# A change to a kernel

A Trainium2 kernel in Tile for eight cores. Each change is traced through the code before it is run; then its result is given, and at the end why.

## The inputs

From the reference program:

~~~python
kernel_name = 'mk_macaron_d1_jaxref_r2_6da5e8'
~~~

The reference program's inputs, by name, type and shape, before any split over the cores:

~~~text
L0_attn_x: bfloat16 [8, 1024, 512]
L0_attn_Wq: bfloat16 [512, 512]
L0_attn_bq: bfloat16 [512]
L0_attn_Wk: bfloat16 [512, 512]
L0_attn_bk: bfloat16 [512]
L0_attn_Wv: bfloat16 [512, 512]
L0_attn_bv: bfloat16 [512]
L0_attn_Wo: bfloat16 [512, 512]
L0_attn_bo: bfloat16 [512]
L0_ffn_w_router: bfloat16 [512, 32]
L0_ffn_w_gate: bfloat16 [32, 512, 512]
L0_ffn_w_up: bfloat16 [32, 512, 512]
L0_ffn_w_down: bfloat16 [32, 512, 512]
~~~

## The kernel

This version passes the check below.

~~~python
import numpy as np
import concourse.bass as bass
import concourse.tile as tile
from concourse import mybir, replica_groups
from concourse.replica_groups import CoreAddress
F32 = mybir.dt.float32
F16 = mybir.dt.float16
BF16 = mybir.dt.bfloat16
I32 = mybir.dt.int32
U32 = mybir.dt.uint32
ALU = mybir.AluOpType
ACT = mybir.ActivationFunctionType
AX = mybir.AxisListType
GROUPS = [list(range(8))]
T, D, E, C = 8192, 512, 32, 320
MS = 108
CS = 3 * MS
EPS = 1e-5
def input_shard_spec():
    ax = ("core_a", "core_b", "hbm")
    return {
        "L0_ffn_w_gate": (ax, None, None),
        "L0_ffn_w_up": (ax, None, None),
        "L0_ffn_w_down": (ax, None, None),
    }
def _consts():
    p = np.arange(128)
    j = np.arange(8)
    c = np.arange(CS)
    slot = (c % MS) * 3 + c // MS
    slot = np.where(slot < C, slot, -1)
    e = np.arange(E)
    f32 = np.concatenate(
        [
            np.tile(e - 64.0, (128, 1)),
            np.tile((e % 4) * 8 * CS + (e // 4) * CS, (128, 1)),
        ],
        1,
    ).astype(np.float32)
    tid1 = np.repeat(j[None, :] * 128 + p[:, None] + 1, E, axis=1)
    tid2 = np.repeat((j // 2)[None, :] * 256 + p[:, None] * 2 + (j % 2)[None, :] + 1, E, axis=1)
    perm = np.where((p[None, :] % 32 < 16) & (p[:, None] == p[None, :] + 16), -1.0, 0.0)
    perm = perm + ((p[None, :] % 32 >= 16) & (p[:, None] == p[None, :] - 16))
    f16 = np.concatenate(
        [
            (p[:, None] < p[None, :]),
            np.ones((128, 128)),
            np.eye(128),
            np.tile(slot, (128, 1)),
            tid1,
            tid2,
            np.tile(e - 64.0, (128, 8)),
            perm,
        ],
        1,
    ).astype(np.float16)
    r, a = p[:32] // 4, p[:32] % 4
    s4 = (a[:, None] == np.arange(4)[None, :]).astype(np.float16)
    sel = np.concatenate([s4, s4 * (1024.0 * r[:, None])], 1).astype(np.float16)
    mask = np.repeat((np.arange(8)[None, :] < np.arange(8)[:, None])[:, :, None], 128, 2)
    inv = 1.0 / 10000.0 ** (np.arange(0, 32, 2, dtype=np.float32) / 32)
    fr = np.arange(1024, dtype=np.float32)[None, :] * inv[:, None]
    ang = np.tile(fr, (8, 1))
    rope = np.stack([np.cos(ang), np.sin(ang)], 1).astype(np.float16)
    return f32, f16, sel, mask.astype(np.float16), rope
def kernel(tc, ins, outs):
    nc = tc.nc
    from contextlib import ExitStack
    x_in = ins["L0_attn_x"]
    xflat = x_in.rearrange("b t d -> (b t) d") if hasattr(x_in, "rearrange") else x_in[:, :, :].rearrange("b t d -> (b t) d")
    out = outs[0]
    pid = nc.partition_id()
    cf32, cf16, csel, cmask, crope = _consts()
    import ml_dtypes
    with ExitStack() as st:
        cp = st.enter_context(tc.tile_pool(name="const", bufs=1))
        wp = st.enter_context(tc.tile_pool(name="wts", bufs=1))
        big = st.enter_context(tc.tile_pool(name="big", bufs=1))
        xpool = st.enter_context(tc.tile_pool(name="xpool", bufs=1))
        lnp = st.enter_context(tc.tile_pool(name="lnp", bufs=3))
        x0 = big.tile([128, 8, D], BF16, name="x0")
        for h in range(2):
            nc.sync.dma_start(
                out=x0[:, 4 * h : 4 * h + 4, :],
                in_=x_in[bass.ds(pid, 1), 512 * h : 512 * h + 512, :].rearrange("b (j p) d -> p (b j) d", p=128),
            )
        kf16 = cp.tile([128, cf16.shape[1]], F16, name="kf16")
        nc.scalar.dma_start(out=kf16[:], in_=nc.inline_tensor(cf16, name="kf16c")[:, :])
        wr = cp.tile([128, 4, E], BF16, name="wr")
        nc.scalar.dma_start(out=wr[:], in_=ins["L0_ffn_w_router"][:, :].rearrange("(k p) e -> p k e", p=128))
        kf32 = cp.tile([128, 64], F32, name="kf32")
        nc.scalar.dma_start(out=kf32[:], in_=nc.inline_tensor(cf32, name="kf32c")[:, :])
        ksel = cp.tile([32, 8], F16, name="ksel")
        nc.scalar.dma_start(out=ksel[:], in_=nc.inline_tensor(csel, name="kselc")[:, :])
        kmask = cp.tile([8, 128], F16, name="kmask")
        nc.sync.dma_start(
            out=kmask[:],
            in_=nc.inline_tensor(cmask, name="kmaskc")[bass.ds(pid, 1), :, :].rearrange("b r p -> (b r) p"),
        )
        U, ones, ident = kf16[:, 0:128], kf16[:, 128:256], kf16[:, 256:384]
        slotc = kf16[:, 384 : 384 + CS]
        tids = [kf16[:, 384 + CS + 256 * i : 384 + CS + 256 * (i + 1)] for i in range(2)]
        o = 384 + CS + 512
        eio = kf16[:, o : o + 256].rearrange("p (j e) -> p j e", e=E)
        perm = kf16[:, o + 256 : o + 384]
        rbase = kf32[:, 32:64].unsqueeze(1).to_broadcast([128, 8, 32])
        wg = wp.tile([128, 4, 4, D], BF16, name="wg")
        wu = wp.tile([128, 4, 4, D], BF16, name="wu")
        wd = wp.tile([128, 4, 4, D], BF16, name="wd")
        def load_expert(a, w, n):
            return nc.sync.dma_start(
                out=w[:, a, :, :], in_=ins[f"L0_ffn_w_{n}"][a, :, :].rearrange("(k p) f -> p k f", p=128)
            )
        for a in range(3):
            for w, n in ((wg, "gate"), (wu, "up"), (wd, "down")):
                load_expert(a, w, n)
        wnat = xpool.tile([128, 4, 4, D], BF16, name="x2")
        identb = cp.tile([128, 128], BF16, name="identb")
        bqk = cp.tile([128, 3, 4], BF16, name="bqk")
        brow = cp.tile([128, 2, D], BF16, name="brow")
        cossin = cp.tile([128, 2, 1024], F16, name="cossin")
        bqkf = cp.tile([128, 3, 4], F32, name="bqkf")
        epst = cp.tile([128, 1], F32, name="epst")
        nc.vector.memset(epst[:], EPS)
        wT = {n: wp.tile([128, 4, D], BF16, name=f"wT{n}") for n in ("q", "k", "v", "o")}
        def wait_for(load, after):
            tc.add_manual_dep(
                load.ins,
                after.ins.name,
                mybir.DependencyInfo(mybir.DependencyClass.Sync, mybir.DependencyReason.DATA),
                reason="stays behind what is more urgent",
            )
        def load_between(after):
            for w, n in ((wg, "gate"), (wu, "up")):
                wait_for(load_expert(3, w, n), after)
        def late_loads(after):
            loads = [load_expert(3, wd, "down")]
            for i, n in enumerate(("q", "k", "v", "o")):
                loads.append(
                    nc.sync.dma_start(
                        out=wnat[:, i, :, :], in_=ins[f"L0_attn_W{n}"][:, :].rearrange("(k p) d -> p k d", p=128)
                    )
                )
            loads.append(
                nc.sync.dma_start(
                    out=identb[:],
                    in_=nc.inline_tensor(np.eye(128).astype(ml_dtypes.bfloat16), name="identbc")[:, :],
                )
            )
            loads.append(nc.sync.dma_start(out=cossin[:], in_=nc.inline_tensor(crope, name="ropec")[:, :, :]))
            loads.append(
                nc.sync.dma_start(out=brow[:, 1, :], in_=ins["L0_attn_bo"][:].unsqueeze(0).to_broadcast([128, D]))
            )
            for i, n in enumerate(("bq", "bk", "bv")):
                loads.append(
                    nc.sync.dma_start(out=bqk[:, i, :], in_=ins[f"L0_attn_{n}"][:].rearrange("(k p) -> p k", p=128))
                )
            for load in loads:
                wait_for(load, after)
        def prep_weights(pp):
            for i, n in enumerate(("v", "k", "q", "o")):
                for kd in range(4):
                    pt = pp.tile([128, D], BF16, name="ptr")
                    for ko in range(4):
                        nc.tensor.transpose(
                            pt[:, 128 * ko : 128 * ko + 128],
                            wnat[:, "qkvo".index(n), ko, 128 * kd : 128 * kd + 128],
                            identb[:],
                        )
                    eng = nc.vector.tensor_copy if kd % 2 else nc.scalar.copy
                    eng(out=wT[n][:, kd, :], in_=pt[:])
            nc.vector.tensor_copy(out=bqkf[:], in_=bqk[:])
        def stats(src, n, rows, tagp):
            st6 = lnp.tile([128, n, 6], F32, name=f"st6{tagp}")
            mv = lnp.tile([128, n, 2], F32, name=f"mv{tagp}")
            for i in range(n):
                nc.vector.bn_stats(out=st6[:rows, i, :], in_=src(i))
            for i in range(n):
                nc.vector.bn_aggr(out=mv[:rows, i, :], in_=st6[:rows, i, :])
            return mv
        def rstd_act(mv, n, rows, tagp):
            y = lnp.tile([128, n], F32, name=f"ly{tagp}")
            nc.scalar.activation(out=y[:rows], in_=mv[:rows, :, 1], func=ACT.Sqrt, bias=epst[:rows, 0:1], scale=1.0)
            nc.vector.reciprocal(out=y[:rows], in_=y[:rows])
            return y
        def rstd_dve(mv, n, rows, tagp):
            v = lnp.tile([128, n], F32, name=f"lv{tagp}")
            y = lnp.tile([128, n], F32, name=f"ly{tagp}")
            t = lnp.tile([128, n], F32, name=f"lt{tagp}")
            w = lnp.tile([128, n], F32, name=f"lw{tagp}")
            nc.vector.tensor_scalar(out=v[:rows], in0=mv[:rows, :, 1], scalar1=EPS, scalar2=None, op0=ALU.add)
            nc.vector.tensor_scalar(
                out=w[:rows], in0=mv[:rows, :, 1], scalar1=EPS, scalar2=-0.5, op0=ALU.add, op1=ALU.mult
            )
            nc.vector.tensor_scalar(
                out=y[:rows].bitcast(I32),
                in0=v[:rows].bitcast(I32),
                scalar1=-0.5,
                scalar2=1597463007.0,
                op0=ALU.mult,
                op1=ALU.add,
            )
            for _ in range(3):
                nc.vector.tensor_tensor(out=t[:rows], in0=y[:rows], in1=y[:rows], op=ALU.mult)
                nc.vector.tensor_tensor(out=t[:rows], in0=t[:rows], in1=w[:rows], op=ALU.mult)
                nc.vector.scalar_tensor_tensor(
                    out=y[:rows], in0=t[:rows], scalar=1.5, in1=y[:rows], op0=ALU.add, op1=ALU.mult
                )
            return y
        def norm_dve(src, dst, n, rows, mv, y):
            for i in range(n):
                nc.vector.tensor_scalar(
                    out=dst(i),
                    in0=src(i),
                    scalar1=mv[:rows, i, 0:1],
                    scalar2=y[:rows, i : i + 1],
                    op0=ALU.subtract,
                    op1=ALU.mult,
                )
        def norm_act(src, dst, n, rows, mv, y, tagp):
            nb = lnp.tile([128, n], F32, name=f"nb{tagp}")
            nc.vector.scalar_tensor_tensor(
                out=nb[:rows], in0=mv[:rows, :, 0], scalar=-1.0, in1=y[:rows], op0=ALU.mult, op1=ALU.mult
            )
            for i in range(n):
                nc.scalar.activation(
                    out=dst(i),
                    in_=src(i),
                    func=ACT.Identity,
                    bias=nb[:rows, i : i + 1],
                    scale=y[:rows, i : i + 1],
                )
        def transpose_tiles(pp, src, n, rows, dst, col):
            for i in range(n):
                pt = pp.tile([128, 4, 128], F16, name="ptr")
                for k in range(4):
                    nc.tensor.transpose(
                        pt[:, k, :rows], src[:rows, i, 128 * k : 128 * k + 128], ident[:rows, :rows]
                    )
                eng = nc.scalar.copy if i % 2 == 0 else nc.vector.tensor_copy
                eng(out=dst[:, :, col(i) : col(i) + rows], in_=pt[:, :, :rows])
        ytab = [nc.dram_tensor(f"ytab{l}", [4 * 8 * CS, D], BF16) for l in range(2)]
        xall = nc.dram_tensor("xall", [T, D], F16)
        mg = st.enter_context(tc.tile_pool(name="mg", bufs=1))
        class Route:
            def __init__(self, l):
                self.l = l
                self.m = mg.tile([128, 8], F32, name="mx")
                self.eq = mg.tile([128, 8, E], F16, name="eq")
                self.idx = mg.tile([128, 8], F16, name="idx")
                self.OH = mg.tile([128, 8, E], F16, name="OH")
                self.cnt = mg.tile([1, E], F16, name="cnt")
                self.call = mg.tile([8, E], F16, name="call")
            def run(self, lg, pc):
                self.lg = lg
                nc.vector.tensor_reduce(out=self.m[:], in_=lg, axis=AX.X, op=ALU.max)
                self.mb = self.m[:].unsqueeze(2).to_broadcast([128, 8, E])
                nc.vector.tensor_tensor(out=self.eq[:], in0=lg, in1=self.mb, op=ALU.is_equal)
                nc.vector.tensor_tensor(out=self.eq[:], in0=self.eq[:], in1=eio, op=ALU.mult)
                nc.vector.tensor_reduce(out=self.idx[:], in_=self.eq[:], axis=AX.X, op=ALU.min)
                nc.vector.tensor_tensor(
                    out=self.OH[:], in0=eio, in1=self.idx[:].unsqueeze(2).to_broadcast([128, 8, E]), op=ALU.is_equal
                )
                for j in range(8):
                    nc.tensor.matmul(
                        pc[0:1, 0:E], lhsT=ones[:, 0:1], rhs=self.OH[:, j, :], start=(j == 0), stop=(j == 7)
                    )
                nc.vector.tensor_copy(out=self.cnt[:], in_=pc[0:1, 0:E])
                gather_small(self.call, self.cnt)
        def gather_small(dst, src):
            with tc.collective(replica_groups=GROUPS, shared_outs=[dst[:]], sems=1) as cc:
                inc = cc.remote_dma_broadcast_einops(
                    dst[:], src[:], remote_sem=cc.sems[0], repeat="R p f -> S (R p) f"
                )
                cc.wait_inc(cc.sems[0], inc, acquire=[dst[:]])
        def moe(l, rt, logits, gather_src, counted, extra, between, tail):
            with ExitStack() as ms:
                sp = ms.enter_context(tc.tile_pool(name=f"m{l}", bufs=1))
                hp = ms.enter_context(tc.tile_pool(name=f"h{l}", bufs=2))
                pp = ms.enter_context(
                    tc.tile_pool(name=f"mp{l}", bufs=2, space=bass.MemoryType.PSUM, reuse_waits="tile")
                )
                def bank(name):
                    return pp.tile([128, 512], F32, name=name)
                if logits is not None:
                    rt.run(logits(sp, pp, bank), bank("up"))
                lg, mb, OH, call = rt.lg, rt.mb, rt.OH, rt.call
                OHf = OH[:].rearrange("p j e -> p (j e)")
                prb = bank("yp")
                pr = prb[:, 0:256]
                nc.tensor.matmul(pr, lhsT=U, rhs=OHf, start=True, stop=False)
                for s in range(1, 8):
                    nc.tensor.matmul(
                        prb[:, s * E : 256], lhsT=ones, rhs=OHf[:, : (8 - s) * E], start=False, stop=False
                    )
                counted(
                    nc.tensor.matmul(
                        pr,
                        lhsT=kmask[:],
                        rhs=call[:].unsqueeze(1).to_broadcast([8, 8, E]),
                        start=False,
                        stop=True,
                    )
                )
                LT = sp.tile([128, 8, E], F16, name=f"LT{l}")
                nc.vector.tensor_tensor(
                    out=LT[:], in0=OH[:], in1=tids[l].rearrange("p (j e) -> p j e", e=E), op=ALU.mult
                )
                t2 = sp.tile([128, 8, E], F32, name=f"t2{l}")
                nc.vector.tensor_tensor(
                    out=t2[:], in0=pr.rearrange("p (j e) -> p j e", e=E), in1=OH[:], op=ALU.mult
                )
                pos = sp.tile([128, 8], F32, name=f"pos{l}")
                nc.vector.tensor_reduce(out=pos[:], in_=t2[:], axis=AX.X, op=ALU.add)
                OP = sp.tile([128, 8, CS], F16, name=f"OP{l}")
                ptab = bank("up")
                for j in range(8):
                    nc.vector.tensor_scalar(
                        out=OP[:, j, :], in0=slotc, scalar1=pos[:, j : j + 1], scalar2=None, op0=ALU.is_equal
                    )
                    nc.tensor.matmul(
                        ptab[0:32, 0:CS], lhsT=LT[:, j, :], rhs=OP[:, j, :], start=(j == 0), stop=(j == 7)
                    )
                tab = sp.tile([32, CS], F16, name=f"tab{l}")
                nc.vector.tensor_copy(out=tab[:], in_=ptab[0:32, 0:CS])
                tin = sp.tile([32, CS], F16, name=f"tin{l}")
                with tc.collective(replica_groups=GROUPS, shared_outs=[tin[:]], sems=1) as cc:
                    inc = cc.remote_dma_broadcast_einops(
                        tin[:], tab[:], remote_sem=cc.sems[0], rearrange="R (S a) f -> S (R a) f"
                    )
                    cc.wait_inc(cc.sems[0], inc, acquire=[tin[:]])
                ind = sp.tile([32, CS], F16, name=f"ind{l}")
                nc.vector.tensor_scalar(out=ind[:], in0=tin[:], scalar1=1.0, scalar2=None, op0=ALU.min)
                pib = bank("yp")
                pidx = pib[:, 0:12].rearrange("p (i a) -> p i a", a=4)
                for i in range(3):
                    cols = slice(i * MS, (i + 1) * MS)
                    nc.tensor.matmul(pidx[:MS, i, :], lhsT=tin[:, cols], rhs=ksel[:, 0:4], start=True, stop=False)
                    nc.tensor.matmul(pidx[:MS, i, :], lhsT=ind[:, cols], rhs=ksel[:, 4:8], start=False, stop=True)
                gi = sp.tile([128, 3, 4], I32, name=f"gi{l}")
                nc.vector.tensor_scalar(
                    out=gi[:MS], in0=pidx[:MS], scalar1=-1.0, scalar2=0.0, op0=ALU.add, op1=ALU.max
                )
                xg = sp.tile([128, 12, D], gather_src.dtype, name=f"xg{l}")
                for a in range(4):
                    for i in range(3):
                        last = nc.gpsimd.indirect_dma_start(
                            out=xg[:MS, 3 * a + i, :],
                            out_offset=None,
                            in_=gather_src,
                            in_offset=bass.IndirectOffsetOnAxis(ap=gi[:MS, i, a : a + 1], axis=0),
                        )
                with tc.issue_after(last.ins):
                    extra(hp, last)
                L = sp.tile([128, 8, E], F32, name=f"L{l}")
                nc.vector.tensor_tensor(out=L[:], in0=lg, in1=mb, op=ALU.subtract)
                gate = mg.tile([128, 8], F32, name="gate")
                acc = sp.tile([128, 8], F32, name=f"acc{l}")
                nc.vector.tensor_scalar(
                    out=acc[:], in0=pos[:], scalar1=float(C), scalar2=0.5, op0=ALU.is_lt, op1=ALU.mult
                )
                nc.vector.tensor_tensor(out=t2[:], in0=OH[:], in1=rbase, op=ALU.mult)
                rowf = sp.tile([128, 8], F32, name=f"rowf{l}")
                nc.vector.tensor_reduce(out=rowf[:], in_=t2[:], axis=AX.X, op=ALU.add)
                posc = sp.tile([128, 8], F32, name=f"posc{l}")
                nc.vector.tensor_scalar(
                    out=posc[:], in0=pos[:], scalar1=float(C - 1), scalar2=None, op0=ALU.min
                )
                nc.vector.tensor_tensor(out=rowf[:], in0=rowf[:], in1=posc[:], op=ALU.add)
                rowi = mg.tile([128, 8], I32, name="rowi")
                nc.vector.tensor_copy(out=rowi[:], in_=rowf[:])
                nc.scalar.activation(out=L[:], in_=L[:], func=ACT.Exp)
                nc.vector.tensor_reduce(out=gate[:], in_=L[:], axis=AX.X, op=ALU.add)
                nc.vector.reciprocal(out=gate[:], in_=gate[:])
                nc.vector.tensor_tensor(out=gate[:], in0=gate[:], in1=acc[:], op=ALU.mult)
                yt = ytab[l][:, :].rearrange("(a r p i) d -> a r p (i d)", a=4, r=8, i=3)
                yv = [yt[a] for a in range(4)]
                arrivals = []
                with tc.collective(replica_groups=GROUPS, shared_outs=list(yv), sems=5) as cc:
                    for a in range(4):
                        if l == 0:
                            xgn = hp.tile([128, 3, D], F16, name="xgn")
                            src = lambda i: xg[:MS, 3 * a + i, :]
                            dst = lambda i: xgn[:MS, i, :]
                            mv = stats(src, 3, MS, "g")
                            y = (rstd_act if a < 2 else rstd_dve)(mv, 3, MS, "g")
                            norm_dve(src, dst, 3, MS, mv, y)
                        else:
                            xgn = xg[:, 3 * a : 3 * a + 3, :]
                        xT = hp.tile([128, 4, CS], F16, name="xT")
                        transpose_tiles(pp, xgn, 3, MS, xT, lambda i: MS * i)
                        for i0, i1 in ((0, 3),) if a < 3 else ((0, 2), (2, 3)):
                            cols = slice(MS * i0, MS * i1)
                            nc_ = MS * (i1 - i0)
                            hT = hp.tile([128, 4, CS], BF16, name="hT")
                            for mf in range(4):
                                gp = bank("gp")
                                up = bank("up")
                                for w, ps in ((wg, gp), (wu, up)):
                                    for k in range(4):
                                        nc.tensor.matmul(
                                            ps[:, 0:nc_],
                                            lhsT=w[:, a, k, 128 * mf : 128 * mf + 128],
                                            rhs=xT[:, k, cols],
                                            start=(k == 0),
                                            stop=(k == 3),
                                        )
                                sg = hp.tile([128, CS], BF16, name="sg")
                                nc.scalar.activation(out=sg[:, 0:nc_], in_=gp[:, 0:nc_], func=ACT.Silu)
                                nc.vector.tensor_tensor(
                                    out=hT[:, mf, 0:nc_], in0=up[:, 0:nc_], in1=sg[:, 0:nc_], op=ALU.mult
                                )
                            yS = hp.tile([128, 3, D], BF16, name="yS")
                            for i in range(i1 - i0):
                                yp = bank("yp")
                                for k in range(4):
                                    lastmm = nc.tensor.matmul(
                                        yp[:MS],
                                        lhsT=hT[:, k, i * MS : (i + 1) * MS],
                                        rhs=wd[:, a, k, :],
                                        start=(k == 0),
                                        stop=(k == 3),
                                    )
                                eng = nc.vector.tensor_copy if i % 2 else nc.scalar.copy
                                lastev = eng(out=yS[:MS, i, :], in_=yp[:MS])
                            ysrc = yS[:MS, 0 : i1 - i0, :].rearrange("p i d -> p (i d)")
                            ydst = yv[a][:, :, D * i0 : D * i1]
                            inc = cc.remote_dma_broadcast_einops(
                                ydst, ysrc, remote_sem=cc.sems[len(arrivals)], repeat="R p f -> S R p f"
                            )
                            arrivals.append((inc, ydst))
                            if a < 3:
                                between(hp, a, lastev)
                    for n, (inc, ydst) in enumerate(arrivals):
                        cc.wait_inc(cc.sems[n], inc, acquire=[ydst])
                with tc.issue_after(lastmm.ins), tc.issue_after(lastev.ins):
                    tail(pp)
            return gate, rowi
        def gather_y(l, gy, rowi, j):
            return nc.gpsimd.indirect_dma_start(
                out=gy[:, j, :],
                out_offset=None,
                in_=ytab[l][:, :],
                in_offset=bass.IndirectOffsetOnAxis(ap=rowi[:, j : j + 1], axis=0),
            )
        x1 = big.tile([128, 8, D], F32, name="x1")
        xn = big.tile([128, 8, D], F16, name="xn")
        def logits0(sp, pp, bank):
            for h in range(2):
                src = lambda i: x0[:, 4 * h + i, :]
                dst = lambda i: xn[:, 4 * h + i, :]
                mv = stats(src, 4, 128, f"a{h}")
                y = rstd_act(mv, 4, 128, f"a{h}")
                if h == 0:
                    norm_act(src, dst, 4, 128, mv, y, "a")
                else:
                    norm_dve(src, dst, 4, 128, mv, y)
            xnT = sp.tile([128, 4, 1024], F16, name="xnT")
            lg = bank("gp")[:, 0:256].rearrange("p (j e) -> p j e", e=E)
            transpose_tiles(pp, xn, 8, 128, xnT, lambda i: 128 * i)
            for j in range(8):
                for k in range(4):
                    nc.tensor.matmul(
                        lg[:, j, :],
                        lhsT=xnT[:, k, 128 * j : 128 * j + 128],
                        rhs=wr[:, k, :],
                        start=(k == 0),
                        stop=(k == 3),
                    )
            return lg
        def add_half_norm(hp, dst, src, js):
            halves = []
            for j in js:
                xh = hp.tile([128, D], F16, name="xh")
                halves.append(
                    nc.gpsimd.tensor_scalar(out=xh[:], in0=xn[:, j, :], scalar1=0.5, scalar2=None, op0=ALU.mult)
                )
                nc.gpsimd.tensor_tensor(out=dst[:, j, :], in0=xh[:], in1=src[:, j, :], op=ALU.add)
            return halves
        def between0(hp, a, after):
            for half in add_half_norm(hp, x1, x0, range(3 * a, min(3 * a + 3, 8))):
                wait_for(half, after)
        def tail0(pp):
            prep_weights(pp)
            dummy = lnp.tile([128, 1], F32, name="dummy")
            nc.scalar.activation(out=dummy[:], in_=epst[:], func=ACT.Sqrt)
        gate, rowi = moe(0, Route(0), logits0, xflat, load_between, lambda hp, i: late_loads(i), between0, tail0)
        gy = mg.tile([128, 8, D], BF16, name="gy")
        xa = big.tile([128, 8, D], F16, name="x0")
        PEO = {mybir.EngineType.PE, mybir.EngineType.Activation}
        xav = xall[:, :].rearrange("(r q p j) d -> q r p (j d)", r=8, q=4, p=128)
        sc = 1.0 / float(np.sqrt(32.0))
        x2 = xpool.tile([128, 8, D], F32, name="x2")
        lgS = big.tile([128, 8, E], F32, name="lgS")
        with ExitStack() as as_:
            ap_ = as_.enter_context(tc.tile_pool(name="att", bufs=1, reuse_waits="tile"))
            wk = as_.enter_context(tc.tile_pool(name="attw", bufs=2, reuse_waits="tile"))
            xaT = ap_.tile([128, 4, 1024], F16, name="xaT")
            qT = ap_.tile([128, 4, 1024], F16, name="qT")
            kT = ap_.tile([128, 4, 1024], F16, name="kT")
            v = ap_.tile([128, 8, D], F16, name="v")
            oT = ap_.tile([128, 4, 1024], F16, name="oT")
            cneg = ap_.tile([128, 1], F32, name="cneg")
            def qk(n, dst, bi, g, h, psm, names, on_dve):
                cs = slice(512 * h, 512 * h + 512)
                pm = psm.tile([128, 512], F32, name=names[0])
                for k in range(4):
                    nc.tensor.matmul(
                        pm[:],
                        lhsT=wT[n][:, k, 128 * g : 128 * g + 128],
                        rhs=xaT[:, k, cs],
                        start=(k == 0),
                        stop=(k == 3),
                    )
                q0 = wk.tile([128, 512], F16, name="q0")
                bias = bqkf[:, bi, g : g + 1]
                if on_dve:
                    nc.vector.tensor_scalar(out=q0[:], in0=pm[:], scalar1=bias, scalar2=None, op0=ALU.add)
                else:
                    nc.scalar.activation(out=q0[:], in_=pm[:], func=ACT.Identity, bias=bias, scale=1.0)
                yield
                pr = psm.tile([128, 512], F32, name=names[1])
                nc.tensor.matmul(pr[:], lhsT=perm, rhs=q0[:], start=True, stop=True)
                ta = wk.tile([128, 512], F16, name="ta")
                tb = wk.tile([128, 512], F16, name="tb")
                nc.gpsimd.tensor_tensor(out=ta[:], in0=q0[:], in1=cossin[:, 0, cs], op=ALU.mult)
                nc.vector.tensor_tensor(out=tb[:], in0=pr[:], in1=cossin[:, 1, cs], op=ALU.mult)
                nc.vector.tensor_tensor(out=dst[:, g, cs], in0=ta[:], in1=tb[:], op=ALU.add)
                yield
            with tc.tile_pool(name="pq1", bufs=2, space=bass.MemoryType.PSUM, reuse_waits="tile") as pp:
                mvs, rss, pms = {}, {}, {}
                for j in range(8):
                    gather_y(0, gy, rowi, j)
                with tc.manual_schedule(engines=PEO | {mybir.EngineType.DVE}):
                    for jj in range(12):
                        if jj < 8:
                            j = jj
                            nc.vector.scalar_tensor_tensor(
                                out=x1[:, j, :],
                                in0=gy[:, j, :],
                                scalar=gate[:, j : j + 1],
                                in1=x1[:, j, :],
                                op0=ALU.mult,
                                op1=ALU.add,
                            )
                            mvs[j] = stats(lambda i: x1[:, j, :], 1, 128, "b")
                            y = rss[j] = lnp.tile([128, 1], F32, name="lyb")
                            nc.scalar.activation(
                                out=y[:], in_=mvs[j][:, :, 1], func=ACT.Sqrt, bias=epst[:, 0:1], scale=1.0
                            )
                        if 1 <= jj < 9:
                            j = jj - 1
                            nc.vector.reciprocal(out=rss[j][:], in_=rss[j][:])
                            norm_act(
                                lambda i: x1[:, j, :], lambda i: xa[:, j, :], 1, 128, mvs[j], rss[j], "b"
                            )
                        if 2 <= jj < 10:
                            j = jj - 2
                            transpose_tiles(pp, xa[:, j : j + 1, :], 1, 128, xaT, lambda i: 128 * j)
                        if 3 <= jj < 11:
                            j = jj - 3
                            pms[j] = pm = pp.tile([128, 512], F32, name="pm")
                            for k in range(4):
                                nc.tensor.matmul(
                                    pm[:],
                                    lhsT=xaT[:, k, 128 * j : 128 * j + 128],
                                    rhs=wT["v"][:, k, :],
                                    start=(k == 0),
                                    stop=(k == 3),
                                )
                        if jj >= 4:
                            j = jj - 4
                            (nc.scalar.copy if j % 2 else nc.vector.tensor_copy)(out=v[:, j, :], in_=pms[j][:])
                for u in [("k", kT, 1, 0, 0), ("k", kT, 1, 0, 1), ("q", qT, 0, 0, 0), ("q", qT, 0, 0, 1)]:
                    for _ in qk(*u, pp, ("pm", "pr"), False):
                        pass
                m4 = ap_.tile([128, 4], F32, name="m4")
                for hd in range(4):
                    ps = pp.tile([128, 512], F32, name="smp")
                    nc.tensor.matmul(
                        ps[:],
                        lhsT=qT[32 * hd : 32 * hd + 32, 0, 0:1024:8],
                        rhs=kT[32 * hd : 32 * hd + 32, 0, 0:1024:2],
                        start=True,
                        stop=True,
                        tile_position=(32 * hd, 0),
                    )
                    nc.vector.tensor_reduce(out=m4[:, hd : hd + 1], in_=ps[:], axis=AX.X, op=ALU.max)
                m1 = ap_.tile([128, 1], F32, name="m1")
                nc.vector.tensor_reduce(out=m1[:], in_=m4[:], axis=AX.X, op=ALU.add)
                m1h = ap_.tile([128, 1], F16, name="m1h")
                nc.vector.tensor_scalar(out=m1h[:], in0=m1[:], scalar1=-1.35 * sc / 512.0, scalar2=None, op0=ALU.mult)
                pcn = pp.tile([128, 512], F32, name="smp")
                nc.tensor.matmul(pcn[:, 0:1], lhsT=ones, rhs=m1h[:], start=True, stop=True)
                nc.vector.tensor_copy(out=cneg[:], in_=pcn[:, 0:1])
                for j in range(8):
                    nc.gpsimd.tensor_tensor(out=x1[:, j, :], in0=x1[:, j, :], in1=brow[:, 1, :], op=ALU.add)
            xnT2 = ap_.tile([128, 4, 256], F16, name="xnT2")
            smax = ap_.tile([128, 16], F32, name="smax")
            smin = ap_.tile([128, 16], F32, name="smin")
            def send_xn(qc):
                with tc.collective(replica_groups=GROUPS, shared_outs=[xav[qc]], sems=1) as cc:
                    inc = cc.remote_dma_broadcast_einops(
                        xav[qc],
                        xn[:, 2 * qc : 2 * qc + 2, :].rearrange("p j d -> p (j d)"),
                        remote_sem=cc.sems[0],
                        repeat="R p f -> S R p f",
                    )
                    cc.wait_inc(cc.sems[0], inc, acquire=[xav[qc]])
            def token_tail(pss, psm, qc):
                js = (2 * qc, 2 * qc + 1)
                for j in js:
                    if qc == 3 and j == js[1]:
                        po = pss.tile([128, 2, 2, 256], F32, name="s2")[:].rearrange("p a b c -> p (a b c)")[:, 0:D]
                    else:
                        po = psm.tile([128, D], F32, name="misc")[:]
                    for g in range(4):
                        nc.tensor.matmul(
                            po,
                            lhsT=oT[:, g, 128 * j : 128 * j + 128],
                            rhs=wT["o"][:, g, :],
                            start=(g == 0),
                            stop=(g == 3),
                        )
                        yield
                    nc.vector.tensor_tensor(out=x2[:, j, :], in0=x1[:, j, :], in1=po, op=ALU.add)
                src = lambda i: x2[:, js[i], :]
                mv = stats(src, 2, 128, "c")
                y = (rstd_act if qc == 3 else rstd_dve)(mv, 2, 128, "c")
                norm_dve(src, lambda i: xn[:, js[i], :], 2, 128, mv, y)
                if qc == 3:
                    return
                send_xn(qc)
                for _ in range(3):
                    yield
                for _ in token_logits(psm, qc):
                    yield
            def token_logits(psm, qc):
                js = (2 * qc, 2 * qc + 1)
                pt = psm.tile([128, 4, 2, 128], F16, name="misc")
                for i, j in enumerate(js):
                    for k in range(4):
                        nc.tensor.transpose(pt[:, k, i, :], xn[:, j, 128 * k : 128 * k + 128], ident)
                nc.vector.tensor_copy(out=xnT2[:].rearrange("p k (i c) -> p k i c", i=2), in_=pt[:])
                yield
                yield
                pl = psm.tile([128, 2, E], F32, name="misc")
                for i, j in enumerate(js):
                    for k in range(4):
                        nc.tensor.matmul(
                            pl[:, i, :],
                            lhsT=xnT2[:, k, 128 * i : 128 * i + 128],
                            rhs=wr[:, k, :],
                            start=(k == 0),
                            stop=(k == 3),
                        )
                nc.vector.tensor_copy(out=lgS[:, js[0] : js[1] + 1, :], in_=pl[:])
                if qc < 3:
                    add_half_norm(wk, x2, x2, js)
                yield
            zero = ap_.tile([128, 1], F32, name="zero")
            nc.vector.memset(zero[:], 0.0)
            fl = ap_.tile([128, 4], F32, name="fl")
            flh = ap_.tile([128, 1], F16, name="flh")
            fls = ap_.tile([1, 1], F16, name="fls")
            fla = ap_.tile([1, 8], F16, name="fla")
            fli = ap_.tile([1, 1], I32, name="fli")
            def extremes(avs, u):
                nc.vector.tensor_reduce(out=smax[:, u : u + 1], in_=avs[:, 1, :], axis=AX.X, op=ALU.max)
                nc.vector.tensor_reduce(out=smin[:, u : u + 1], in_=avs[:, 1, :], axis=AX.X, op=ALU.min)
            def send_flag(psm):
                nc.vector.tensor_reduce(out=fl[:, 0:1], in_=smax[:], axis=AX.X, op=ALU.max)
                nc.vector.tensor_reduce(out=fl[:, 1:2], in_=smin[:], axis=AX.X, op=ALU.min)
                nc.vector.tensor_scalar(out=fl[:, 2:3], in0=fl[:, 0:1], scalar1=1e33, scalar2=None, op0=ALU.is_lt)
                nc.vector.scalar_tensor_tensor(
                    out=flh[:], in0=fl[:, 1:2], scalar=1e-32, in1=fl[:, 2:3], op0=ALU.is_gt, op1=ALU.mult
                )
                pf = psm.tile([128, 512], F32, name="av")
                nc.tensor.matmul(pf[0:1, 0:1], lhsT=ones[:, 0:1], rhs=flh[:], start=True, stop=True)
                nc.vector.tensor_copy(out=fls[:], in_=pf[0:1, 0:1])
                with tc.collective(replica_groups=GROUPS, shared_outs=[fla[:]], sems=1) as cc:
                    inc = cc.remote_dma_broadcast_einops(
                        fla[:], fls[:], remote_sem=cc.sems[0], repeat="R p f -> S p (R f)"
                    )
                    cc.wait_inc(cc.sems[0], inc, acquire=[fla[:]])
                with nc.allow_low_precision(reason="counts up to 1024"):
                    nc.vector.tensor_reduce(out=fli[:], in_=fla[:], axis=AX.X, op=ALU.add)
            def row_maxima(pss, psa, pP):
                mx = pP.tile([128, 16], F32, name="rmx", bufs=1)
                mT = pP.tile([128, 4, 1024], BF16, name="rmT", bufs=1)
                mw = pP.tile([128, 4, 128], BF16, name="rmw", bufs=1)
                nc.vector.memset(mw[:], 0.0)
                warm = psa.tile([128, 512], F32, name="av")
                for _ in range(8):
                    nc.tensor.matmul(warm[:], lhsT=ones, rhs=kT[:, 0, 0:512], start=True, stop=True)
                for j in range(8):
                    for h in range(16):
                        g, r0 = h // 4, 32 * (h % 4)
                        s2 = pss.tile([128, 2, 2, 256], F32, name="s2")
                        sf = s2[:].rearrange("p a b c -> p (a b c)")
                        for kh in range(2):
                            nc.tensor.matmul(
                                sf[:, 512 * kh : 512 * kh + 512],
                                lhsT=qT[r0 : r0 + 32, g, 128 * j : 128 * j + 128],
                                rhs=kT[r0 : r0 + 32, g, 512 * kh : 512 * kh + 512],
                                start=True,
                                stop=True,
                                tile_position=(r0, 0),
                            )
                        nc.vector.tensor_reduce(out=mx[:, h : h + 1], in_=sf, axis=AX.X, op=ALU.max)
                    nc.vector.tensor_scalar(
                        out=mw[:, :, 0:128:32],
                        in0=mx[:].rearrange("p (g h) -> p g h", h=4),
                        scalar1=-1.0,
                        scalar2=None,
                        op0=ALU.mult,
                    )
                    pt = psa.tile([128, 4, 128], BF16, name="misc")
                    for g in range(4):
                        nc.tensor.transpose(pt[:, g, :], mw[:, g, :], identb[:])
                    nc.vector.tensor_copy(out=mT[:, :, 128 * j : 128 * j + 128], in_=pt[:])
                return mT
            def attend(exact):
                with tc.tile_pool(name=f"ps1{exact}", bufs=3, space=bass.MemoryType.PSUM, reuse_waits="tile") as pss, tc.tile_pool(
                    name=f"ps2{exact}", bufs=1, space=bass.MemoryType.PSUM, reuse_waits="tile"
                ) as psa, tc.tile_pool(name=f"pP{exact}", bufs=2 if exact else 5, reuse_waits="tile") as pP:
                    steps = [(qc, g, kp) for g in range(4) for qc in range(2) for kp in range(4)]
                    steps += [(qc, g, kp) for qc in (2, 3) for g in range(4) for kp in range(4)]
                    P_of, av_of = {}, {}
                    mT = row_maxima(pss, psa, pP) if exact else None
                    def scores(n):
                        qc, g, kp = steps[n]
                        cs = slice(256 * qc, 256 * qc + 256)
                        sl = [pss.tile([128, 2, 2, 256], F32, name="s2") for _ in range(2)]
                        for kk in range(2):
                            kt = 2 * kp + kk
                            for hd in range(4):
                                r0 = 32 * hd
                                nc.tensor.matmul(
                                    sl[hd // 2][:, hd % 2, kk, :],
                                    lhsT=kT[r0 : r0 + 32, g, 128 * kt : 128 * kt + 128],
                                    rhs=qT[r0 : r0 + 32, g, cs],
                                    start=True,
                                    stop=not exact,
                                    tile_position=(r0, 0),
                                )
                                if exact:
                                    nc.tensor.matmul(
                                        sl[hd // 2][:, hd % 2, kk, :],
                                        lhsT=ones[r0 : r0 + 1, :],
                                        rhs=mT[r0 : r0 + 1, g, cs],
                                        start=False,
                                        stop=True,
                                        tile_position=(r0, 0),
                                    )
                        P_of[n] = []
                        for s in sl:
                            P = pP.tile([128, 2, 2, 256], BF16, name="P")
                            nc.scalar.activation(out=P[:], in_=s[:], func=ACT.Exp, bias=(zero if exact else cneg)[:, 0:1], scale=sc)
                            P_of[n].append(P)
                    def accum(n):
                        qc, g, kp = steps[n]
                        cs = slice(256 * qc, 256 * qc + 256)
                        if kp == 0:
                            av_of[g] = psa.tile([128, 2, 256], F32, name="av")
                        av = av_of[g]
                        P = P_of.pop(n)
                        for w in range(2):
                            for kk in range(2):
                                kt = 2 * kp + kk
                                for hd in range(4):
                                    r0 = 32 * hd
                                    hc = 128 * g + r0
                                    nc.tensor.matmul(
                                        av[r0 : r0 + 32, w, :],
                                        lhsT=v[:, kt, hc : hc + 32] if w == 0 else ones[:, 0:32],
                                        rhs=P[hd // 2][:, hd % 2, kk, :],
                                        start=(w == 0 and kt == 0),
                                        stop=(w == 1 and kt == 7),
                                        tile_position=(0, r0),
                                    )
                        if kp == 3:
                            avs = wk.tile([128, 2, 256], F32, name="avs")
                            nc.vector.tensor_copy(out=avs[:], in_=av[:])
                            u = 4 * qc + g
                            last = u == 15
                            if last:
                                extremes(avs, u)
                                if not exact:
                                    send_flag(psa)
                            for h in range(2 if last else 1):
                                w = 128 if last else 256
                                hs = slice(w * h, w * h + w)
                                rc = wk.tile([128, w], F32, name=f"rc{w}")
                                nc.vector.reciprocal(out=rc[:], in_=avs[:, 1, hs])
                                nc.vector.tensor_tensor(out=rc[:], in0=avs[:, 0, hs], in1=rc[:], op=ALU.mult)
                                nc.vector.tensor_scalar(
                                    out=oT[:, g, 256 * qc + w * h : 256 * qc + w * h + w],
                                    in0=rc[:],
                                    scalar1=bqkf[:, 2, g : g + 1],
                                    scalar2=None,
                                    op0=ALU.add,
                                )
                            if not last:
                                extremes(avs, u)
                    with tc.manual_schedule(engines=PEO):
                        fill = []
                        if not exact:
                            for g in range(1, 4):
                                for u in (("k", kT, 1, g, 0), ("k", kT, 1, g, 1), ("q", qT, 0, g, 0)):
                                    fill.append(qk(*u, psa, ("misc", "misc"), True))
                                fill.append(iter((None, None)))
                            for g in range(1, 4):
                                fill.append(qk("q", qT, 0, g, 1, psa, ("misc", "misc"), True))
                        def piece():
                            while fill:
                                if next(fill[0], fill) is not fill:
                                    return
                                fill.pop(0)
                        scores(0)
                        for n in range(len(steps)):
                            if n + 1 < len(steps):
                                scores(n + 1)
                            accum(n)
                            for _ in range(1 if n < 46 else 2):
                                piece()
                            if n == 31:
                                assert not fill
                                fill = [iter((None, None)), token_tail(pss, psa, 0), token_tail(pss, psa, 1)]
                            if n == 47:
                                fill.append(token_tail(pss, psa, 2))
                        assert not fill
                        for _ in token_tail(pss, psa, 3):
                            pass
            rt = Route(1)
            attend(False)
            good = nc.values_load(fli[0:1, 0:1], min_val=0, max_val=1024)
            with tc.If(good < 1024):
                attend(True)
            dummy = lnp.tile([128, 1], F32, name="dummy")
            nc.scalar.activation(out=dummy[:], in_=epst[:], func=ACT.Silu)
            with tc.tile_pool(name="prt", bufs=1, space=bass.MemoryType.PSUM, reuse_waits="tile") as pp:
                for _ in token_logits(pp, 3):
                    pass
                pc = pp.tile([128, 512], F32, name="prt")
                rt.run(lgS[:], pc)
            send_xn(3)
            add_half_norm(wk, x2, x2, (6, 7))
        fo = big.tile([128, 8, D], BF16, name="x0")
        gate, rowi = moe(1, rt, None, xall[:, :], lambda i: None, lambda hp, i: None, lambda hp, a, i: None, lambda pp: None)
        gy = mg.tile([128, 8, D], BF16, name="gy")
        lands = [wp.tile([128, 2, 8, D], BF16, name=n) for n in ("wg", "wu", "wd")]
        halves = [wp.tile([128, 4, D], BF16, name=f"wT{n}") for n in ("q", "k")]
        def slot(r, j):
            if r < 7:
                return lands[(r - 1) // 2][:, (r - 1) % 2, j, :]
            return halves[j // 4][:, j % 4, :]
        node = lambda arm, r: replica_groups.logical_to_physical_core_id(
            arm.logical - arm.logical % 8 + r, arm.node_id_4
        )
        shared = [t[:] for t in lands + halves]
        def combine(j):
            gather_y(1, gy, rowi, j)
            nc.vector.scalar_tensor_tensor(
                out=fo[:, j, :],
                in0=gy[:, j, :],
                scalar=gate[:, j : j + 1],
                in1=x2[:, j, :],
                op0=ALU.mult,
                op1=ALU.add,
            )
        with tc.collective(replica_groups=GROUPS, shared_outs=shared, sems=8) as cc:
            def send(j):
                for arm in tc.SwitchCoreId([mybir.EngineType.Pool], n=128):
                    r = arm.logical % 8
                    masks = [replica_groups.get_dma_mask_from_physical(node(arm, s), node(arm, 0)) for s in range(8)]
                    dst = CoreAddress.from_physical(node(arm, 0))
                    if r:
                        cc.remote_dma(
                            slot(r, j),
                            fo[:, j, :],
                            remote_sem=cc.sems[j],
                            pid=dst.pnc,
                            routing_id=dst.rid,
                            dma_engine_mask=masks[r],
                        )
                    else:
                        if j == 0:
                            cc.wait_entry_barrier(synchronizes=shared)
                        cc.wait_inc(
                            cc.sems[j],
                            sum(bin(x).count("1") for x in masks[1:]),
                            acquire=[slot(s, j) for s in range(1, 8)],
                        )
            with tc.manual_schedule(engines={mybir.EngineType.Pool}):
                for j in range(8):
                    combine(j)
                    if j >= 3:
                        send(j - 3)
                for j in range(5, 8):
                    send(j)
        with tc.If(pid == 0):
            order = [(0, j) for j in range(4)]
            for j in range(8):
                order += [(r, j) for r in range(1, 8)]
                if j < 4:
                    order.append((0, 4 + j))
            for n, (r, j) in enumerate(order):
                (nc.sync, nc.scalar)[n % 2].dma_start(
                    out=out[r, 128 * j : 128 * j + 128, :], in_=fo[:, j, :] if r == 0 else slot(r, j)
                )
~~~

## The check

Each version is built for the chip and then run in the instruction-level simulator with its race detector on. The run must end, and the outputs must be finite and agree with the reference within bounds. A version can fail by a data race, a semaphore race, a deadlock, NaN or inf, wrong values, a read of memory that it has not written, or a refusal by the build. The simulator fills memory that was never written with NaN and refuses most reads of bytes that still belong to an earlier tile. Tile gives a tile its slot at its first write; tiles of one tag take their slots in the order in which the code first writes them, while other ready work may be reordered; a deadlock over slots is found when the kernel is built.

## Change 1, to the kernel above

~~~diff
--- before.py
+++ after.py
@@ -512,6 +512,8 @@
                         start=(k == 0),
                         stop=(k == 3),
                     )
+                    if k == 1:
+                        yield
                 q0 = wk.tile([128, 512], F16, name="q0")
                 bias = bqkf[:, bi, g : g + 1]
                 if on_dve:
@@ -622,7 +624,8 @@
                             start=(g == 0),
                             stop=(g == 3),
                         )
-                        yield
+                        if g % 2:
+                            yield
                     nc.vector.tensor_tensor(out=x2[:, j, :], in0=x1[:, j, :], in1=po, op=ALU.add)
                 src = lambda i: x2[:, js[i], :]
                 mv = stats(src, 2, 128, "c")
@@ -809,7 +812,6 @@
                             for g in range(1, 4):
                                 for u in (("k", kT, 1, g, 0), ("k", kT, 1, g, 1), ("q", qT, 0, g, 0)):
                                     fill.append(qk(*u, psa, ("misc", "misc"), True))
-                                fill.append(iter((None, None)))
                             for g in range(1, 4):
                                 fill.append(qk("q", qT, 0, g, 1, psa, ("misc", "misc"), True))
                         def piece():
@@ -822,14 +824,15 @@
                             if n + 1 < len(steps):
                                 scores(n + 1)
                             accum(n)
-                            for _ in range(1 if n < 46 else 2):
+                            piece()
+                            if n in (0, 2, 4, 9, 17) or n > 58:
                                 piece()
                             if n == 31:
-                                assert not fill
-                                fill = [iter((None, None)), token_tail(pss, psa, 0), token_tail(pss, psa, 1)]
+                                fill += [iter((None, None)), token_tail(pss, psa, 0), token_tail(pss, psa, 1)]
                             if n == 47:
-                                fill.append(token_tail(pss, psa, 2))
-                        assert not fill
+                                fill += [token_tail(pss, psa, 2)]
+                        while fill:
+                            piece()
                         for _ in token_tail(pss, psa, 3):
                             pass
             rt = Route(1)
~~~

### Trace

1. The hunks in order.
 - Hunk 1: `qk` gains `if k == 1: yield` inside its matmul loop. It touches `pm` (tag "misc" in `psa`, or "pm" in the earlier pool).
 - Hunk 2: `token_tail` yields only for odd `g`. It touches `po` (tag "misc").
 - Hunk 3: the two-piece spacer `fill.append(iter((None, None)))` goes.
 - Hunk 4: a new rule for when pieces run, `fill +=` in place of rebinding, both `assert not fill` gone, and a drain loop `while fill: piece()`. No shape, semaphore or index changes.

2. Pieces per generator. `piece()` returns after one yield. An exhausted generator gives back `fill`, is popped, and the loop moves to the next, so exhaustion costs no piece.
 - New `qk`: piece 1 is matmuls k=0,1; piece 2 is k=2,3 and the write of `q0`; piece 3 is `pr`, `ta`, `tb` and the `dst` add, then the last yield. That is 3 pieces, formerly 2.
 - The first list holds 9 units in the g loop plus 3 for `q` half 1, so 12 × 3 = 36 pieces.

3. Is each `kT`/`qT` slice written before `scores` reads it? Steps 0..31 are n = 8g + 4qc + kp, and `scores(n + 1)` is issued in iteration n ahead of that iteration's pieces.
 - g=1 is first read by `scores(8)`, issued in iteration 7. Units k0, k1, q0 of g=1 need 9 pieces. Iterations 0..6 give 7, plus extras at 0, 2, 4: 10. Running count: 2, 3, 5, 6, 8, 9, 10. The ninth falls in iteration 5.
 - g=2 is first read by `scores(16)`, issued in iteration 15. It needs 18; iterations 0..14 give 15 + 4 (0, 2, 4, 9) = 19.
 - g=3 is first read by `scores(24)`, issued in iteration 23. It needs 27; iterations 0..22 give 23 + 5 = 28.
 - Each margin is one piece. Had the spacers stayed, g=2 would have needed 20 against 19; their removal goes with the new counts.
 - Columns: `q` half 0 covers qc 0 and 1 (columns 0..511), and both `k` halves are among the nine. Covered.

4. `q` half 1 for g=1..3 is read first at n=36 (qc=2, g=1), issued in iteration 35; n=32 uses g=0, made in the pq1 pool. The 36th piece falls in iteration 30 (31 + 5). Iteration 31's `piece()` only pops the exhausted last generator and leaves `fill` empty, so the removed assertion at n == 31 would still hold. No token tail shares the list with a `qk`.

5. Does `fill +=` break the closure? `fill` is a local of `attend`; `piece` reads it without assigning it. `+=` extends the same list, and `next(fill[0], fill) is not fill` still compares against that object. In `attend(True)` the list begins empty, `piece()` does nothing up to n=31, and the tails are then added alike. The name resolves in both passes.

6. Token tails. With `if g % 2`, each j yields twice, so 4; then three yields after `send_xn`, then three from `token_logits`: 10 pieces, formerly 14. After n=31: 2 + 10 + 10 = 22 pieces, plus 10 more at n=47. Available in iterations 32..63: 32, plus 5 for n = 59..63, so 37 against 32.
 - Tails 0 and 1: tail 0 begins in iteration 34. It needs `oT` of qc 0, whose last group finishes with accum(27); tail 1 needs qc 1, finished with accum(31). Both precede.
 - By n=47, 16 of 22 are used, so tail 2 is queued behind tail 1. It starts in iteration 54. Its `oT` columns are finished by accum(47), written before the append.
 - Tail 2's fifth piece, overall the 27th, carries `send_xn(2)` in iteration 58. Its last piece, the 32nd, is in iteration 61. `while fill` then finds nothing left, or only finished generators to pop, and it ends in either case.

7. PSUM: can the mid-accumulation yield let another write into `pm`'s bank? `psa` has `bufs=1` with tags "av" and "misc", one 2 KiB bank each; `pss` has three `s2` of 2 banks. That is 6 + 2 = 8 banks, unchanged. Between k=1 and k=2 the PE now runs `scores(n+1)` into `s2` and `accum` into `av`.
 - The Trainium skill's PSUM page limits a `first_mm` clear to the one bank holding its output. `start=(w == 0 and kt == 0)` clears the av bank and `start=True` in `scores` clears s2 banks, so the bits of `misc` keep their state and k=2,3 add onto k=0,1.
 - `misc` itself has no other writer meanwhile: generators in `fill` run one after another, and `send_flag` takes tag "av".

8. Could the held `misc` slot cause a cycle? PE order is fixed by `manual_schedule(engines=PEO)`. While `pm` is half done, PE proceeds through `scores` and `accum`; these need `s2`, `av`, `P` and earlier slices of `kT`/`qT`, none produced from the unfinished `pm` (step 3 puts every needed unit earlier in the order). `pr` takes the slot after the `q0` copy reads `pm`; the next `pm` takes it after `tb` reads `pr`. First writes within the tag are pm, pr, pm, pr in code order. The same chain holds for `po`, `pt`, `pl`. No cycle appears.

9. The half-done `po` is also left across steps, now after g=1 rather than after each g. It lies in the same single "misc" bank with no competitor. For qc == 3, tail 3 runs after the drain, and its second `po` takes an `s2` slot when no more scores are issued. Its `return` for qc == 3 stays after the normalisation. The order of writers is kept.

10. Other rotating tiles: `q0`, `ta`, `tb` have 2 slots in `wk`, and generators remain serial, so no more than one unit's tiles are open in trace order. `xnT2` is single and rewritten per `token_logits`; successive tails read it with matmuls before the next copy, and Tile records the write-after-read dependency.

11. Collectives: does the new timing reorder them? Old: 46 onward ran two pieces, and tail 2's ninth piece, the 39th overall, fell in iteration 58. New: also 58. `send_flag` is traced in accum(63), after all three `send_xn`. The sequence send 0, 1, 2, flag is kept, alike on every core, so no wait changes partner. Each collective keeps its own `cc.sems[0]` wait.

12. The pq1 use: `for _ in qk(*u, pp, ("pm", "pr"), False): pass` exhausts the generator at once, so the additional yield emits nothing. The later `rt.run` and `token_logits(pp, 3)` are untouched.

13. Weighing: the instructions are the same, only interleaved differently. The riskiest access is `scores(16)` reading g=2 slices, met with one piece to spare (19 against 18) through `if n in (0, 2, 4, 9, 17)`. The second is the split `pm` accumulation, closed by the private "misc" bank. No ordering, slot or value fault was found; the forecast is that the version passes.

Verdict before the run: it passes the check (chance of passing: 93 in 100).

### Result

The version passed the check.

## Why change 1 passed

A near version read memory that it had not written, or went out of bounds:

~~~text
concourse.bass_interp.WorkerFailure: Worker process crashed during simulation: 1 (exit code 1), 2 (exit code 1), 3 (exit code 1), 4 (exit code 1), 5 (exit code 1), 6 (exit code 1), 7 (exit code 1), 8 (exit code 1)
Worker 1 raised RuntimeError: Attempt to read data for sbuf tensor qT_1083 (id: 127) accessed memory that's potentially conflicting with
- OP0_329 (line 315, id: 45)
(The other workers' errors are in this exception's `raised`, and on stderr.)
~~~

From that version to this one:

~~~diff
--- before.py
+++ after.py
@@ -826,5 +826,5 @@
                             accum(n)
                             piece()
-                            if n in (0, 8, 16) or n > 58:
+                            if n in (0, 2, 4, 9, 17) or n > 58:
                                 piece()
                             if n == 31:
~~~

The tightest place is the deadline at which `scores(n + 1)`, issued ahead of iteration n's pieces, reads a new group's `kT`/`qT` slices. The added `if k == 1: yield` makes each `qk` three pieces, so a group's three units need nine. `scores(8)`, `scores(16)` and `scores(24)` therefore need 9, 18 and 27 finished pieces.

With `if n in (0, 2, 4, 9, 17) or n > 58:` the counts on arrival are 7+3=10, 15+4=19 and 23+5=28, one to spare each time. Dropping `fill.append(iter((None, None)))` matters too: with spacers, `scores(16)` would need 20 against 19.

The near version differs only in `(0, 8, 16)`. It has 7+1=8, 15+2=17 and 23+3=26, one short each time. At `scores(8)` both `kT` units are done (6 pieces) and the `q` unit has done two, so `nc.vector.tensor_tensor(out=dst[:, g, cs]...)` for group 1 of `qT` is still untraced. The message fits: a read of `qT_1083` meets bytes that an earlier tile, `OP0_329`, had used. That group 1 is the slice read is likely; the message gives no index.

The deciding rule is that dependencies are recorded in the order in which the code issues its accesses: a slice's write must be traced before its read, or nothing makes the read wait for it.

On a chip. No chip run of this version is shown, and a pass in the simulator leaves that open.

The trace in hindsight. The forecast was right. Step 3 decided it: its running count 2, 3, 5, 6, 8, 9, 10 and the totals 19 against 18 and 28 against 27 recount correctly. It named the one-piece margin that the near version lacks. Step 4's 36th piece in iteration 30, and step 6's 32 tail pieces against 37 places with the last in iteration 61, also recount. The pass leaves no open doubt on the split `misc` accumulation or on a slot cycle in the simulator. No step rested on left-out lines.

To carry over. When generators that produce operands are cut into more pieces or run on a new schedule, count the pieces finished before each first read, taking into account that `scores(n + 1)` is issued before iteration n's pieces, and do so for every group.
